# A change to a kernel

A Trainium2 kernel in Tile for eight cores. Each change is traced through the code before it is run; then its result is given, and at the end why.

## The inputs

From the reference program:

~~~python
kernel_name = 'mk_recurrent_d1_jaxref_r8_78caa7'
~~~

The reference program's inputs, by name, type and shape, before any split over the cores:

~~~text
L0_attn_hidden_states: bfloat16 [2, 1024, 512]
L0_attn_in_proj_w: bfloat16 [10304, 512]
L0_attn_conv_weight: bfloat16 [6144, 4]
L0_attn_conv_bias: bfloat16 [6144]
L0_attn_dt_bias: bfloat16 [64]
L0_attn_A_log: bfloat16 [64]
L0_attn_D: bfloat16 [64]
L0_attn_norm_weight: bfloat16 [4096]
L0_attn_out_proj_w: bfloat16 [512, 4096]
L0_ffn_lora_A: bfloat16 [8, 16, 512]
L0_ffn_lora_B: bfloat16 [8, 512, 16]
L0_ffn_W: bfloat16 [512, 512]
L0_ffn_bias: bfloat16 [512]
L0_ffn_lora_weights: bfloat16 [8]
~~~

## The kernel

This version passes the check below.

~~~python
from contextlib import ExitStack
import concourse.bass as bass
from concourse import mybir
from concourse.kernels.custom_comms.mesh import (
    tile_mesh_allgather_device,
    tile_mesh_reducescatter_device,
)
dt = mybir.dt
ALU = mybir.AluOpType
AF = mybir.ActivationFunctionType
BF = dt.bfloat16
F32 = dt.float32
ALL = ("core_a", "core_b", "hbm")
RG = [list(range(8))]
B, L, DM = 2, 1024, 512
NBLK, CPB, Q = 4, 4, 128
LOG_FLOOR = -87.0
NEG = -30000.0
def input_shard_spec():
    return {
        "L0_attn_dt_bias": (ALL,),
        "L0_attn_A_log": (ALL,),
        "L0_attn_D": (ALL,),
        "L0_attn_norm_weight": (ALL,),
        "L0_attn_out_proj_w": (None, ALL),
        "L0_ffn_lora_B": (None, ALL, None),
        "L0_ffn_W": (ALL, None),
        "L0_ffn_bias": (ALL,),
    }
def kernel(tc, ins, outs):
    nc = tc.nc
    V, S, G, T = nc.vector, nc.scalar, nc.gpsimd, nc.tensor
    X = ins["L0_attn_hidden_states"]
    W = ins["L0_attn_in_proj_w"]
    CW, CB_ = ins["L0_attn_conv_weight"], ins["L0_attn_conv_bias"]
    out = outs[0]
    pid = nc.partition_id()
    ET = mybir.EngineType
    with ExitStack() as es:
        cp = es.enter_context(tc.sbuf_pool(name="const", bufs=1))
        wp = es.enter_context(tc.sbuf_pool(name="work", bufs=2))
        kp = es.enter_context(tc.sbuf_pool(name="chunk", bufs=3))
        pmm = es.enter_context(tc.psum_pool(name="pmm", bufs=4))
        psm = es.enter_context(tc.psum_pool(name="psm", bufs=1))
        py = es.enter_context(tc.psum_pool(name="py", bufs=1))
        pos = es.enter_context(tc.psum_pool(name="pos", bufs=1))
        pto = es.enter_context(tc.psum_pool(name="pto", bufs=1))
        xs = [cp.tile([128, CPB, DM], BF, name=f"xs{n}") for n in range(NBLK)]
        xT = [cp.tile([128, CPB * 4, Q], BF, name=f"xT{n}") for n in range(NBLK)]
        wT = {nm: cp.tile([128, 4, r], BF, name=f"wT{nm}") for nm, r in (("c", 128), ("b", 128), ("x", 512), ("z", 512))}
        hb = cp.tile([128, 6, 2, 3 + L], BF, name="hb")
        Gt = cp.tile([128, 16, 128], BF, name="Gt")
        R = cp.tile([128, 8, CPB, 128], BF, name="R")
        ones = cp.tile([128, 128], BF, name="ones")
        mh = cp.tile([128, 4], F32, name="mh")
        ident = cp.tile([128, 128], BF, name="ident")
        triu = cp.tile([128, 128], BF, name="triu")
        tril = cp.tile([128, 128], BF, name="tril")
        diag = cp.tile([128, 4, 3, 128], BF, name="diag")
        gm = cp.tile([128, 63], BF, name="gm")
        wdf = cp.tile([128, 4, 72], BF, name="wdf")
        Aneg = cp.tile([128, 8], F32, name="Aneg")
        woT = cp.tile([128, 4, DM], BF, name="woT")
        xcol = cp.tile([128, 16, 64], BF, name="xcol")
        Sst = [cp.tile([128, 512], BF, name=f"Sst{i}") for i in range(2)]
        blk = [dict() for _ in range(NBLK)]
        ck = [dict() for _ in range(16)]
        def load_x(n, c0, c1, eng):
            b, hf = divmod(n, 2)
            eng.dma_start(out=xs[n][:, c0:c1],
                          in_=X[b, hf * 512 + c0 * 128:hf * 512 + c1 * 128, :].rearrange("(c p) d -> p c d", p=128))
        def load_wT(nm, off, rows):
            nc.sync.dma_start_transpose(wT[nm][:], W[bass.ds(pid * rows + off, rows), :])
        def small(name, shape, src, eng):
            t = cp.tile(shape, BF, name=name)
            eng.dma_start(out=t[:], in_=src)
            return t
        bc128 = lambda k, w: ins[k][:].unsqueeze(0).broadcast_to([128, w])
        def pool_diag():
            for bk in range(4):
                G.tensor_tensor(out=diag[:, bk], in0=ident[:].unsqueeze(1).broadcast_to([128, 3, 128]),
                                in1=cwx[:, bk, 1:4].unsqueeze(2).broadcast_to([128, 3, 128]), op=ALU.mult)
        def pool_mask():
            G.affine_select(out=gm[:], in_=ones[:, 0:63], compare_op=ALU.is_ge, fill=0.0, base=-2,
                            pattern=[[-2, 63]], channel_multiplier=1)
            for cmp, fill, base, pat, cm in (
                    (ALU.is_ge, 0.0, 0, [[0, 8], [1, 128]], -2),
                    (ALU.is_ge, 0.0, 1, [[0, 8], [-1, 128]], 2),
                    (ALU.not_equal, 1.0, -64, [[-1, 8], [0, 128]], 1),
                    (ALU.not_equal, 1.0, -72, [[-1, 8], [0, 128]], 1)):
                G.affine_select(out=R[:, :, 0, :], in_=R[:, :, 0, :], compare_op=cmp, fill=fill, base=base, pattern=pat, channel_multiplier=cm)
        def prep_small_weights():
            lbT = cp.tile([128, 64], BF, name="lbT")
            pl = psm.tile([128, 512], BF, name="psm")
            T.transpose(pl[:, 0:64], lbs[:].rearrange("o n r -> o (n r)"), ident[0:64, 0:64])
            S.copy(out=lbT[:], in_=pl[:, 0:64])
            pw = pmm.tile([128, 512], F32, name="pmm")
            pwv = pw[:, 0:288].rearrange("p (k o) -> p k o", k=4)
            for k in range(4):
                ks = slice(k * 128, (k + 1) * 128)
                T.matmul(pwv[:, k, 8:72], lhsT=wf_n[:, ks], rhs=ident[0:64, 0:64], start=True, stop=False)
                T.matmul(pwv[:, k, 8:72], lhsT=la_n[:, ks], rhs=lbT[:], start=False, stop=True)
                T.matmul(pwv[:, k, 0:8], lhsT=wdt_n[:, ks], rhs=ident[0:8, 0:8], start=True, stop=True)
            S.copy(out=wdf[:], in_=pwv)
        def ln_stats(n, cs):
            w = len(cs)
            st = wp.tile([128, w, 6], F32, name=f"st{w}")
            mv = wp.tile([128, w, 2], F32, name=f"mv{w}")
            rs = wp.tile([128, w], F32, name=f"rs{w}")
            for i, c in enumerate(cs):
                V.bn_stats(out=st[:, i], in_=xs[n][:, c])
                V.bn_aggr(out=mv[:, i], in_=st[:, i])
            V.tensor_scalar(out=rs[:], in0=mv[:, :, 1], scalar1=1e-5, scalar2=None, op0=ALU.add)
            G.tensor_tensor(out=rs[:], in0=rs[:], in1=mh[:, 0:w], op=ALU.pow)
            return n, cs, mv, rs
        def ln_apply(n, cs, mv, rs):
            for i, c in enumerate(cs):
                V.tensor_scalar(out=xs[n][:, c], in0=xs[n][:, c], scalar1=mv[:, i, 0:1], scalar2=rs[:, i:i + 1],
                                op0=ALU.subtract, op1=ALU.mult)
            c0, c1 = cs[0], cs[-1] + 1
            nc.sync.dma_start_transpose(xT[n][:, c0 * 4:c1 * 4], xs[n][:, c0:c1].rearrange("p c d -> p (c d)"))
        def xTk(n, k):
            return xT[n][:].rearrange("p (c k) t -> p c k t", k=4)[:, :, k, :]
        def dtffn(n):
            d = blk[n]
            d["v"] = cp.tile([128, CPB, 8], F32, name=f"dtv{n}")
            d["fpre"] = cp.tile([128, CPB, 64], F32, name=f"fpre{n}")
            p = psm.tile([128, 512], F32, name="psm")
            pv = p[:, 0:288].rearrange("p (c o) -> p c o", c=CPB)
            for c in range(CPB):
                for k in range(4):
                    T.matmul(pv[:, c, :], lhsT=xT[n][:, c * 4 + k, :], rhs=wdf[:, k, :], start=(k == 0), stop=(k == 3))
            V.tensor_tensor(out=d["v"][:], in0=pv[:, :, 0:8],
                            in1=dtb[:].unsqueeze(1).broadcast_to([128, CPB, 8]), op=ALU.add)
            V.tensor_tensor(out=d["fpre"][:], in0=pv[:, :, 8:72],
                            in1=fb[:].unsqueeze(1).broadcast_to([128, CPB, 64]), op=ALU.add)
        def nle():
            S.preload_act_table_set("natural_log_exp_and_others")
        def D_neg(n):
            d = blk[n]
            d["na"] = na = cp.tile([128, CPB, 8], F32, name=f"dtna{n}")
            V.scalar_tensor_tensor(out=na[:], in0=d["v"][:], scalar=-1.0, in1=d["v"][:], op0=ALU.mult, op1=ALU.min)
        def D_chain(n):
            d = blk[n]
            mk = lambda nm, t=F32: cp.tile([128, CPB, 8], t, name=f"{nm}{n}")
            v, na = d["v"], d["na"]
            S.activation(out=na[:], in_=na[:], func=AF.Exp)
            S.activation(out=na[:], in_=na[:], func=AF.Ln, bias=1.0)
            d["dt"] = dtp = mk("dtp")
            V.scalar_tensor_tensor(out=dtp[:], in0=v[:], scalar=0.0, in1=na[:], op0=ALU.max, op1=ALU.add)
            da = mk("da")
            V.tensor_tensor(out=da[:], in0=dtp[:], in1=Aneg[:].unsqueeze(1).broadcast_to([128, CPB, 8]), op=ALU.mult)
            V.tensor_scalar(out=da[:], in0=da[:], scalar1=LOG_FLOOR, scalar2=None, op0=ALU.max)
            d["dah"] = dah = cp.tile([128, 2, CPB, 8], BF, name=f"dah{n}")
            V.tensor_copy(out=dah[:, 0], in_=da[:])
            V.tensor_tensor(out=dah[:, 1], in0=da[:], in1=dah[:, 0], op=ALU.subtract)
            d["ldt"] = ldt = mk("ldt")
            V.tensor_scalar(out=ldt[:], in0=dtp[:], scalar1=1e-18, scalar2=None, op0=ALU.max)
        def D_ldt(n):
            S.activation(out=blk[n]["ldt"][:], in_=blk[n]["ldt"][:], func=AF.Ln)
        def D_cums(n):
            d = blk[n]
            p = psm.tile([128, 512], F32, name="psm")
            dah = d["dah"]
            W8 = CPB * 8
            for i, m in enumerate((triu, tril, ones)):
                for j in range(2):
                    T.matmul(p[:, i * W8:(i + 1) * W8], lhsT=m[:], rhs=dah[:, j].rearrange("p c h -> p (c h)"),
                             start=(j == 0), stop=(j == 1))
            cv = p[:, 0:W8].rearrange("p (c h) -> p c h", c=CPB)
            gs = Gt[:, n * CPB:(n + 1) * CPB]
            q = d["ldt"]
            V.scalar_tensor_tensor(out=q[:], in0=cv, scalar=-1.0, in1=q[:], op0=ALU.mult, op1=ALU.add)
            V.tensor_scalar(out=gs[:, :, 96:104], in0=cv, scalar1=-1.0, scalar2=None, op0=ALU.mult)
            V.scalar_tensor_tensor(out=gs[:, :, 104:112], in0=cv, scalar=-1.0, in1=gs[:, :, 96:104],
                                   op0=ALU.mult, op1=ALU.subtract)
            V.tensor_copy(out=gs[:, :, 64:72], in_=q[:])
            V.tensor_tensor(out=gs[:, :, 72:80], in0=q[:], in1=gs[:, :, 64:72], op=ALU.subtract)
            d["ewd"] = ewd = cp.tile([128, 3, CPB, 8], F32, name=f"ewd{n}")
            S.activation(out=ewd[:].rearrange("p a c h -> p (a c h)"), in_=p[:, 0:3 * W8], func=AF.Exp)
            d["wdt"] = wdt = cp.tile([128, CPB, 8], BF, name=f"wdt{n}")
            V.tensor_tensor(out=wdt[:], in0=ewd[:, 1], in1=d["dt"][:], op=ALU.mult)
            d["dec"] = dec = cp.tile([128, CPB, 8], BF, name=f"dec{n}")
            V.tensor_copy(out=dec[:], in_=ewd[:, 2])
        def segT(n):
            d = blk[n]
            p = psm.tile([128, CPB, 128], BF, name="psm")
            for c in range(CPB):
                T.transpose(p[:, c, :], Gt[:, n * CPB + c, :], ident[:])
            d["ls"] = ls = wp.tile([128, CPB, 128], BF, name="ls")
            V.tensor_copy(out=ls[:], in_=p[:])
            for i in range(2):
                nc.sync.dma_start(out=R[80 + i:81 + i], in_=ls[96 + 8 * i:104 + 8 * i])
            d["Lm"] = wp.tile([128, CPB, 8, 128], BF, name="Lm")
        def seg(n, q):
            d = blk[n]
            c, i = divmod(q, 2)
            p = pmm.tile([128, 512], F32, name="pmm")
            T.matmul(p[:].rearrange("p (h t) -> p h t", h=4), lhsT=d["ls"][0:82, c, :], rhs=R[0:82, i * 4:(i + 1) * 4, c, :],
                     start=True, stop=True)
            S.activation(out=d["Lm"][:, c, i * 4:(i + 1) * 4, :].rearrange("p h t -> p (h t)"), in_=p[:], func=AF.Exp)
        def inproj(n, i, eng=None):
            b, base = n // 2, (n % 2) * 512
            nm, col = ("x", i) if i < 4 else (("b", 0) if i == 4 else ("c", 0))
            p = pmm.tile([128, 512], F32, name="pmm")
            for k in range(4):
                T.matmul(p[:].rearrange("p (c t) -> p c t", c=CPB), lhsT=wT[nm][:, k, col * 128:(col + 1) * 128],
                         rhs=xTk(n, k), start=(k == 0), stop=(k == 3))
            o = hb[:, i, b, 3 + base:3 + base + 512]
            if eng is V:
                V.tensor_copy(out=o, in_=p[:])
            else:
                S.copy(out=o, in_=p[:])
        def tap0(n, bk):
            b, base = n // 2, (n % 2) * 512
            if "h0" not in blk[n]:
                blk[n]["h0"] = wp.tile([128, 4, 512], BF, name="h0")
            V.tensor_scalar(out=blk[n]["h0"][:, bk], in0=hb[:, bk, b, base:base + 512], scalar1=cwx[:, bk, 0:1],
                            scalar2=cbx[:, bk:bk + 1], op0=ALU.mult, op1=ALU.add)
        def convbc(n, i):
            b, base = n // 2, (n % 2) * 512
            w, bias = (cwB, cbB) if i == 4 else (cwC, cbC)
            blk[n][f"cv{i}"] = a = wp.tile([128, 512], F32, name=f"cacc{i}")
            for k in range(4):
                src = hb[:, i, b, base + k:base + k + 512]
                if k == 0:
                    V.tensor_scalar(out=a[:], in0=src, scalar1=w[:, 0:1], scalar2=bias[:], op0=ALU.mult, op1=ALU.add)
                else:
                    V.scalar_tensor_tensor(out=a[:], in0=src, scalar=w[:, k:k + 1], in1=a[:], op0=ALU.mult, op1=ALU.add)
        def silubc(n):
            d = blk[n]
            for i, nm in ((4, "Bch"), (5, "Cch")):
                d[nm] = t = wp.tile([128, CPB, 128], BF, name=nm)
                S.activation(out=t[:].rearrange("p c t -> p (c t)"), in_=d[f"cv{i}"][:], func=AF.Silu)
            d["g"] = g = wp.tile([128, CPB, 64], BF, name="g")
            S.activation(out=g[:], in_=d["fpre"][:], func=AF.Silu)
        def btok(n):
            d = blk[n]
            p = psm.tile([128, CPB, 128], BF, name="psm")
            for c in range(CPB):
                T.transpose(p[:, c, :], d["Bch"][:, c, :], ident[:])
            d["Btok"] = t = wp.tile([128, CPB, 128], BF, name="Btok")
            V.tensor_copy(out=t[:], in_=p[:])
        ph = lambda ap: ap.rearrange("s (p h) -> s p h", h=8)
        bc = lambda ap: ap.unsqueeze(1).broadcast_to([128, 64, 8])
        def convx(i):
            n, c = divmod(i, CPB)
            b, base = n // 2, (n % 2) * 512
            p = pmm.tile([128, 512], F32, name="pmm")
            pv = p[:].rearrange("s (p h) -> s h p", h=8)
            o = base + c * 128
            for bk in range(4):
                for k in range(4):
                    lt = blk[n]["h0"][:, bk, c * 128:(c + 1) * 128] if k == 0 else hb[:, bk, b, o + k:o + k + 128]
                    T.matmul(pv[:, 2 * bk:2 * bk + 2, :], lhsT=lt, rhs=ident[:] if k == 0 else diag[:, bk, k - 1, :],
                             start=(k == 0), stop=(k == 3))
            ck[i]["x"] = x = kp.tile([128, 512], BF, name="xc")
            S.activation(out=x[:], in_=p[:], func=AF.Silu)
        def zproj(i):
            n, c = divmod(i, CPB)
            p = pmm.tile([128, 512], F32, name="pmm")
            for k in range(4):
                T.matmul(p[:], lhsT=xT[n][:, c * 4 + k, :], rhs=wT["z"][:, k, :], start=(k == 0), stop=(k == 3))
            ck[i]["sz"] = sz = kp.tile([128, 512], BF, name="sz")
            S.activation(out=sz[:], in_=p[:], func=AF.Silu)
        def xD(i):
            e = ck[i]
            e["xD"] = y = kp.tile([128, 512], BF, name="xD")
            G.tensor_tensor(out=ph(y[:]), in0=ph(e["x"][:]), in1=bc(Db[:]), op=ALU.mult)
        def xw(i):
            n, c = divmod(i, CPB)
            if n % 2 == 1 and c == CPB - 1:
                return
            e = ck[i]
            e["xw"] = y = kp.tile([128, 512], BF, name="xw")
            G.tensor_tensor(out=ph(y[:]), in0=ph(e["x"][:]), in1=bc(blk[n]["wdt"][:, c, :]), op=ALU.mult)
        def cb(i):
            n, c = divmod(i, CPB)
            d, e = blk[n], ck[i]
            p = psm.tile([128, 512], F32, name="psm")
            T.matmul(p[:, 0:128], lhsT=d["Bch"][:, c, :], rhs=d["Cch"][:, c, :], start=True, stop=True)
            cbm = kp.tile([128, 128], BF, name="cbm")
            V.tensor_tensor(out=cbm[:], in0=p[:, 0:128], in1=triu[:], op=ALU.mult)
            M = d["Lm"][:, c]
            V.tensor_tensor(out=M, in0=M, in1=cbm[:].unsqueeze(1).broadcast_to([128, 8, 128]), op=ALU.mult)
        def yoff(i):
            n, c = divmod(i, CPB)
            e = ck[i]
            if n % 2 == 0 and c == 0:
                e["t2"] = e["xD"]
                return
            p = pos.tile([128, 512], F32, name="pos")
            T.matmul(p[:], lhsT=blk[n]["Cch"][:, c, :], rhs=Sst[n // 2][:], start=True, stop=True)
            t1 = kp.tile([128, 512], BF, name="t1")
            V.tensor_tensor(out=ph(t1[:]), in0=ph(p[:]), in1=bc(blk[n]["ewd"][:, 0, c, :]), op=ALU.mult)
            e["t2"] = t = kp.tile([128, 512], BF, name="t2")
            (V if i == 15 else G).tensor_tensor(out=t[:], in0=t1[:], in1=e["xD"][:], op=ALU.add)
        def state(i):
            n, c = divmod(i, CPB)
            e = ck[i]
            St = Sst[n // 2]
            if n % 2 == 1 and c == CPB - 1:
                return
            p = pos.tile([128, 512], F32, name="pos")
            T.matmul(p[:], lhsT=blk[n]["Btok"][:, c, :], rhs=e["xw"][:], start=True, stop=True)
            if n % 2 == 0 and c == 0:
                V.tensor_copy(out=St[:], in_=p[:])
            else:
                sd = kp.tile([128, 512], BF, name="sd")
                V.tensor_tensor(out=ph(sd[:]), in0=ph(St[:]), in1=bc(blk[n]["dec"][:, c, :]), op=ALU.mult)
                V.tensor_tensor(out=St[:], in0=p[:], in1=sd[:], op=ALU.add)
        def ydiag(i):
            n, c = divmod(i, CPB)
            e = ck[i]
            p = py.tile([128, 512], F32, name="py")
            pv = ph(p[:])
            xv = ph(e["x"][:])
            for h in range(8):
                T.matmul(pv[:, :, h], lhsT=blk[n]["Lm"][:, c, h, :], rhs=xv[:, :, h], start=True, stop=True)
            e["y"] = y = kp.tile([128, 512], BF, name="y")
            V.tensor_tensor(out=y[:].rearrange("s (h p) -> s p h", h=8), in0=pv, in1=ph(e["t2"][:]), op=ALU.add)
            e["yz"] = yz = kp.tile([128, 512], BF, name="yz")
            V.tensor_tensor(out=yz[:], in0=y[:], in1=e["sz"][:], op=ALU.mult)
        def ynorm(i):
            e = ck[i]
            sq = cp.tile([128, 512], BF, name="sq")
            ss = kp.tile([128, 1], F32, name="ss")
            S.activation(out=sq[:], in_=e["y"][:], func=AF.Square, accum_out=ss[:])
            V.tensor_scalar(out=ss[:], in0=ss[:], scalar1=1.0 / 512, scalar2=1e-5, op0=ALU.mult, op1=ALU.add)
            e["rr"] = rr = kp.tile([128, 1], F32, name="rr")
            G.tensor_tensor(out=rr[:], in0=ss[:], in1=mh[:, 0:1], op=ALU.pow)
        def yT(i):
            e = ck[i]
            p = pto.tile([128, 4, 128], BF, name="pto")
            for k in range(4):
                T.transpose(p[:, k, :], e["yz"][:, k * 128:(k + 1) * 128], ident[:])
            e["yT"] = t = kp.tile([128, 4, 128], BF, name="yT")
            V.tensor_copy(out=t[:], in_=p[:])
        def outp(i):
            e = ck[i]
            p = pto.tile([128, 512], F32, name="pto")
            for k in range(4):
                T.matmul(p[:], lhsT=e["yT"][:, k, :], rhs=woT[:, k, :], start=(k == 0), stop=(k == 3))
            j, o = piece_of[i]
            if o == 0:
                po_t[j] = wp.tile([128, len(pieces[j]), DM], BF, name="po")
            S.activation(out=po_t[j][:, o, :], in_=p[:], func=AF.Copy, scale=e["rr"][:])
        pieces = [range(0, 4), range(4, 8), range(8, 12), range(12, 15), range(15, 16)]
        piece_of = {}
        for j, r in enumerate(pieces):
            for i in r:
                piece_of[i] = (j, i - r[0])
        po_t = {}
        xch = {}
        def rscat(j):
            r = pieces[j]
            xch[j] = s = cp.tile([128, len(r), 64], BF, name=f"rsout{j}")
            tile_mesh_reducescatter_device(tc, s[:], po_t[j][:], "R p c (S f) -> S p c f", sizes={"S": 8}, replica_groups=RG)
        def gather(j):
            r = pieces[j]
            w = len(r)
            n, c0 = divmod(r[0], CPB)
            o = cp.tile([128, w, 64], BF, name=f"o{j}")
            V.tensor_tensor(out=o[:], in0=xch[j][:], in1=blk[n]["g"][:, c0:c0 + w], op=ALU.mult)
            V.tensor_tensor(out=o[:], in0=o[:], in1=xcol[:, r[0]:r[0] + w, :], op=ALU.add)
            f = wp.tile([128, w, 8, 64], BF, name="f")
            tile_mesh_allgather_device(tc, f[:], o[:], "R p c f -> S p c R f", replica_groups=RG)
            b, t0 = n // 2, (n % 2) * 512 + c0 * 128
            nc.sync.dma_start(out=out[b, t0:t0 + w * 128, :].rearrange("(c p) d -> p c d", p=128),
                              in_=f[:].rearrange("p c r f -> p c (r f)"))
        start = tc.manual_schedule(engines={ET.PE, ET.Activation, ET.Pool, ET.SP, ET.DVE})
        start.__enter__()
        load_x(0, 0, 2, nc.sync)
        load_x(0, 2, 4, nc.scalar)
        load_wT("c", 9216, 128)
        load_wT("b", 8192, 128)
        load_wT("x", 4096, 512)
        lb_n = small("lb_n", [64, 8, 16], ins["L0_ffn_lora_B"][:, :, :].rearrange("n o r -> o n r"), S)
        lw_b = small("lw_b", [64, 8], ins["L0_ffn_lora_weights"][:].unsqueeze(0).broadcast_to([64, 8]), S)
        wf_n = small("wf_n", [64, DM], ins["L0_ffn_W"][:, :], S)
        la_n = small("la_n", [128, DM], ins["L0_ffn_lora_A"][:, :, :].rearrange("n r d -> (n r) d"), S)
        wdt_n = small("wdt_n", [8, DM], W[bass.ds(pid * 8 + 10240, 8), :], S)
        load_x(1, 0, 4, nc.scalar)
        dtb = small("dtb", [128, 8], bc128("L0_attn_dt_bias", 8), S)
        alog = small("alog", [128, 8], bc128("L0_attn_A_log", 8), S)
        fb = small("fb", [128, 64], bc128("L0_ffn_bias", 64), S)
        cwC = small("cwC", [128, 4], CW[bass.ds(pid * 128 + 5120, 128), :], G)
        cbC = small("cbC", [128, 1], CB_[bass.ds(pid * 128 + 5120, 128)].unsqueeze(1), G)
        cwB = small("cwB", [128, 4], CW[bass.ds(pid * 128 + 4096, 128), :], G)
        V.memset(ones[:], 1.0)
        V.memset(mh[:], -0.5)
        V.memset(hb[:, :, :, 0:3], 0.0)
        V.memset(R[:, :, 0, :], NEG)
        V.memset(Gt[:].rearrange("p c k -> p (c k)").bitcast(dt.uint32), 0)
        V.memset(Gt[:, :, 80:82], -1.0)
        G.affine_select(out=ident[:], in_=ones[:], compare_op=ALU.is_equal, fill=0.0, base=0,
                        pattern=[[-1, 128]], channel_multiplier=1)
        cbB = small("cbB", [128, 1], CB_[bass.ds(pid * 128 + 4096, 128)].unsqueeze(1), G)
        cwx = small("cwx", [128, 4, 4], CW[bass.ds(pid * 512, 512), :].rearrange("(b p) k -> p b k", p=128), G)
        a = ln_stats(0, (0, 1))
        b_ = ln_stats(0, (2, 3))
        ln_apply(*a)
        ln_apply(*b_)
        load_wT("z", 0, 512)
        lbs = cp.tile([64, 8, 16], BF, name="lbs")
        V.scalar_tensor_tensor(out=lbs[:], in0=lb_n[:], scalar=2.0,
                               in1=lw_b[:].unsqueeze(2).broadcast_to([64, 8, 16]), op0=ALU.mult, op1=ALU.mult)
        G.affine_select(out=triu[:], in_=ones[:], compare_op=ALU.is_ge, fill=0.0, base=0,
                        pattern=[[1, 128]], channel_multiplier=-1)
        G.affine_select(out=tril[:], in_=ones[:], compare_op=ALU.is_gt, fill=0.0, base=0,
                        pattern=[[-1, 128]], channel_multiplier=1)
        pool_mask()
        l1 = ln_stats(1, (0, 1, 2, 3))
        nle()
        V.tensor_scalar(out=Aneg[:], in0=alog[:], scalar1=80.0, scalar2=None, op0=ALU.min)
        prep_small_weights()
        S.activation(out=Aneg[:], in_=Aneg[:], func=AF.Exp)
        inproj(0, 5)
        V.tensor_copy(out=Gt[:, :, 0:63], in_=gm[:].unsqueeze(1).broadcast_to([128, 16, 63]))
        V.tensor_scalar(out=Aneg[:], in0=Aneg[:], scalar1=-1.0, scalar2=None, op0=ALU.mult)
        dtffn(0)
        D_neg(0)
        inproj(0, 4)
        ln_apply(*l1)
        load_x(2, 0, 4, nc.sync)
        load_x(3, 0, 4, nc.sync)
        D_chain(0)
        inproj(0, 0)
        D_ldt(0)
        cbx = small("cbx", [128, 4], CB_[bass.ds(pid * 512, 512)].rearrange("(b p) -> p b", p=128), G)
        convbc(0, 5)
        inproj(0, 1)
        D_cums(0)
        for c in range(1, CPB):
            V.tensor_copy(out=R[:, :, c, :], in_=R[:, :, 0, :])
        inproj(0, 2)
        segT(0)
        nc.sync.dma_start_transpose(woT[:], ins["L0_attn_out_proj_w"][:, :])
        inproj(0, 3)
        pool_diag()
        dtffn(1)
        D_neg(1)
        convbc(0, 4)
        Db = small("Db", [128, 8], bc128("L0_attn_D", 8), nc.sync)
        nw = small("nw", [128, 4], ins["L0_attn_norm_weight"][:].rearrange("(b p) -> p b", p=128), nc.sync)
        for b in range(2):
            nc.sync.dma_start(out=xcol[:, b * 8:(b + 1) * 8, :],
                              in_=X[b, :, bass.ds(pid * 64, 64)].rearrange("(c p) o -> p c o", p=128))
        inproj(1, 5)
        D_chain(1)
        inproj(1, 4)
        D_ldt(1)
        seg(0, 0)
        seg(0, 1)
        for bk in range(4):
            tap0(0, bk)
        seg(0, 2)
        D_cums(1)
        inproj(1, 0)
        seg(0, 3)
        seg(0, 4)
        inproj(1, 1)
        seg(0, 5)
        seg(0, 6)
        seg(0, 7)
        silubc(0)
        l2 = ln_stats(2, (0, 1, 2, 3))
        start.__exit__(None, None, None)
        es.enter_context(tc.manual_schedule(engines={ET.PE, ET.Activation, ET.Pool, ET.SP, ET.DVE}))
        fill = {0: [(1, 2)], 1: [(1, 3)], 2: [(2, 5)], 3: [(2, 4), (2, 0)],
                4: [(2, 1)], 5: [(2, 2)], 6: [(2, 3)], 7: [(3, 5), (3, 4)],
                8: [(3, 0)], 9: [(3, 1)], 10: [(3, 2)], 11: [(3, 3)]}
        for s in range(18):
            n, c = divmod(s, CPB)
            i, j, k = s, s - 1, s - 2
            A = i < 16
            Bc = 0 <= j < 16
            Cc = 0 <= k < 16
            nx = n + 1 if A and n + 1 < NBLK else None
            nd = n + 2 if A and n + 2 < NBLK else None
            fl = fill.get(s, [])
            ex = nx is not None and c == 3
            if A:
                convx(i)
                if c == 0:
                    btok(n)
                cb(i)
                xD(i)
            if ex:
                zproj(i)
                silubc(nx)
                nle()
                sg = [(lambda q=q: seg(nx, q)) for q in range(8)]
            else:
                sg = []
            pop = lambda m: [sg.pop(0)() for _ in range(min(m, len(sg)))]
            pop(2)
            if Bc:
                yoff(j)
                pop(1)
                ydiag(j)
            if A:
                xw(i)
            if ex and nd:
                D_neg(nd)
                D_chain(nd)
            pop(1)
            if Bc:
                state(j)
            if Cc:
                yT(k)
            for q in fl[:1]:
                inproj(*q, eng=V if ex else None)
            if A and not ex:
                zproj(i)
            pop(1)
            if ex and nd:
                D_ldt(nd)
            if Cc:
                outp(k)
            pop(1)
            if Bc:
                ynorm(j)
            if ex and nd:
                D_cums(nd)
            pop(1)
            for q in fl[1:]:
                inproj(*q, eng=V if ex else None)
            pop(1)
            if nx:
                if c == 1:
                    convbc(nx, 5)
                if c == 2:
                    segT(nx)
                    convbc(nx, 4)
                if c == 3:
                    for bk in range(4):
                        tap0(nx, bk)
            if nd and c == 2:
                dtffn(nd)
            if s == 0:
                ln_apply(*l2)
                for q in range(4):
                    V.tensor_scalar(out=woT[:, q, :], in0=woT[:, q, :], scalar1=nw[:, q:q + 1], scalar2=None, op0=ALU.mult)
                l3 = ln_stats(3, (0, 1, 2, 3))
            if s == 1:
                ln_apply(*l3)
            if Cc:
                for jj, r in enumerate(pieces):
                    if jj < 4:
                        if k == r[-1]:
                            rscat(jj)
                        if k == r[-1] + 1:
                            gather(jj)
        rscat(4)
        gather(4)
~~~

## The check

Each version is built for the chip and then run in the instruction-level simulator with its race detector on. The run must end, and the outputs must be finite and agree with the reference within bounds. A version can fail by a data race, a semaphore race, a deadlock, NaN or inf, wrong values, a read of memory that it has not written, or a refusal by the build. The simulator fills memory that was never written with NaN and refuses most reads of bytes that still belong to an earlier tile. Tile gives a tile its slot at its first write; tiles of one tag take their slots in the order in which the code first writes them, while other ready work may be reordered; a deadlock over slots is found when the kernel is built.

## Change 1, to the kernel above

~~~diff
--- before.py
+++ after.py
@@ -217,11 +217,13 @@
                 blk[n]["h0"] = wp.tile([128, 4, 512], BF, name="h0")
             V.tensor_scalar(out=blk[n]["h0"][:, bk], in0=hb[:, bk, b, base:base + 512], scalar1=cwx[:, bk, 0:1],
                             scalar2=cbx[:, bk:bk + 1], op0=ALU.mult, op1=ALU.add)
-        def convbc(n, i):
+        def convbc(n, i, ks=range(4)):
             b, base = n // 2, (n % 2) * 512
             w, bias = (cwB, cbB) if i == 4 else (cwC, cbC)
-            blk[n][f"cv{i}"] = a = wp.tile([128, 512], F32, name=f"cacc{i}")
-            for k in range(4):
+            if 0 in ks:
+                blk[n][f"cv{i}"] = wp.tile([128, 512], F32, name=f"cacc{i}")
+            a = blk[n][f"cv{i}"]
+            for k in ks:
                 src = hb[:, i, b, base + k:base + k + 512]
                 if k == 0:
                     V.tensor_scalar(out=a[:], in0=src, scalar1=w[:, 0:1], scalar2=bias[:], op0=ALU.mult, op1=ALU.add)
@@ -293,8 +295,14 @@
             T.matmul(p[:], lhsT=blk[n]["Cch"][:, c, :], rhs=Sst[n // 2][:], start=True, stop=True)
             t1 = kp.tile([128, 512], BF, name="t1")
             V.tensor_tensor(out=ph(t1[:]), in0=ph(p[:]), in1=bc(blk[n]["ewd"][:, 0, c, :]), op=ALU.mult)
+            if not (n % 2 == 1 and c == CPB - 1):
+                e["sd"] = sd = kp.tile([128, 512], BF, name="sd")
             e["t2"] = t = kp.tile([128, 512], BF, name="t2")
             (V if i == 15 else G).tensor_tensor(out=t[:], in0=t1[:], in1=e["xD"][:], op=ALU.add)
+        def sdec(i):
+            n, c = divmod(i, CPB)
+            if "sd" in ck[i]:
+                V.tensor_tensor(out=ph(ck[i]["sd"][:]), in0=ph(Sst[n // 2][:]), in1=bc(blk[n]["dec"][:, c, :]), op=ALU.mult)
         def state(i):
             n, c = divmod(i, CPB)
             e = ck[i]
@@ -306,9 +314,7 @@
             if n % 2 == 0 and c == 0:
                 V.tensor_copy(out=St[:], in_=p[:])
             else:
-                sd = kp.tile([128, 512], BF, name="sd")
-                V.tensor_tensor(out=ph(sd[:]), in0=ph(St[:]), in1=bc(blk[n]["dec"][:, c, :]), op=ALU.mult)
-                V.tensor_tensor(out=St[:], in0=p[:], in1=sd[:], op=ALU.add)
+                V.tensor_tensor(out=St[:], in0=p[:], in1=e["sd"][:], op=ALU.add)
         def ydiag(i):
             n, c = divmod(i, CPB)
             e = ck[i]
@@ -317,6 +323,10 @@
             xv = ph(e["x"][:])
             for h in range(8):
                 T.matmul(pv[:, :, h], lhsT=blk[n]["Lm"][:, c, h, :], rhs=xv[:, :, h], start=True, stop=True)
+            e["p"] = pv
+        def ysum(i):
+            e = ck[i]
+            pv = e["p"]
             e["y"] = y = kp.tile([128, 512], BF, name="y")
             V.tensor_tensor(out=y[:].rearrange("s (h p) -> s p h", h=8), in0=pv, in1=ph(e["t2"][:]), op=ALU.add)
             e["yz"] = yz = kp.tile([128, 512], BF, name="yz")
@@ -470,6 +480,7 @@
         fill = {0: [(1, 2)], 1: [(1, 3)], 2: [(2, 5)], 3: [(2, 4), (2, 0)],
                 4: [(2, 1)], 5: [(2, 2)], 6: [(2, 3)], 7: [(3, 5), (3, 4)],
                 8: [(3, 0)], 9: [(3, 1)], 10: [(3, 2)], 11: [(3, 3)]}
+        bcw = ([(5, (0, 1, 2))], [(5, (3,)), (4, (0, 1))], [(4, (2, 3))], [])
         for s in range(18):
             n, c = divmod(s, CPB)
             i, j, k = s, s - 1, s - 2
@@ -480,62 +491,57 @@
             nd = n + 2 if A and n + 2 < NBLK else None
             fl = fill.get(s, [])
             ex = nx is not None and c == 3
+            sg = [(lambda q=q: seg(nx, q)) for q in range(8)] if ex else []
+            pop = lambda m: [sg.pop(0)() for _ in range(min(m, len(sg)))]
+            if Bc:
+                yoff(j)
+                ydiag(j)
             if A:
-                convx(i)
                 if c == 0:
                     btok(n)
                 cb(i)
+                convx(i)
+                xw(i)
                 xD(i)
+            if Bc:
+                sdec(j)
+                ysum(j)
+                state(j)
             if ex:
                 zproj(i)
-                silubc(nx)
                 nle()
-                sg = [(lambda q=q: seg(nx, q)) for q in range(8)]
-            else:
-                sg = []
-            pop = lambda m: [sg.pop(0)() for _ in range(min(m, len(sg)))]
-            pop(2)
-            if Bc:
-                yoff(j)
-                pop(1)
-                ydiag(j)
-            if A:
-                xw(i)
+            if Cc:
+                yT(k)
+            if nx:
+                for q in bcw[c]:
+                    convbc(nx, *q)
+                if c in (1, 2, 3):
+                    for bk in ((0,), (1,), (2, 3))[c - 1]:
+                        tap0(nx, bk)
             if ex and nd:
                 D_neg(nd)
                 D_chain(nd)
-            pop(1)
-            if Bc:
-                state(j)
-            if Cc:
-                yT(k)
-            for q in fl[:1]:
-                inproj(*q, eng=V if ex else None)
             if A and not ex:
                 zproj(i)
+            if Cc:
+                outp(k)
+            if Bc:
+                ynorm(j)
             pop(1)
             if ex and nd:
                 D_ldt(nd)
-            if Cc:
-                outp(k)
-            pop(1)
-            if Bc:
-                ynorm(j)
+            for q in fl[:1]:
+                inproj(*q, eng=V if ex else None)
+            pop(2)
             if ex and nd:
                 D_cums(nd)
-            pop(1)
+            pop(2)
             for q in fl[1:]:
                 inproj(*q, eng=V if ex else None)
-            pop(1)
-            if nx:
-                if c == 1:
-                    convbc(nx, 5)
-                if c == 2:
-                    segT(nx)
-                    convbc(nx, 4)
-                if c == 3:
-                    for bk in range(4):
-                        tap0(nx, bk)
+            pop(8)
+            if nx and c == 2:
+                segT(nx)
+                silubc(nx)
             if nd and c == 2:
                 dtffn(nd)
             if s == 0:
~~~

### Trace

1. The hunks in order.
   - `convbc` takes `ks`. The tile of tag `cacc4`/`cacc5` is made when 0 is in `ks` and is otherwise taken from `blk[n]`.
   - `yoff` makes tile `sd` (kp, 3 slots) and the new `sdec` writes it. `state` reads `e["sd"]`.
   - `ydiag` keeps its py view in `e["p"]`. `ysum` does the two V adds/multiplies.
   - `bcw` spreads the B/C conv taps over c = 0, 1, 2.
   - The loop body is reordered: `yoff`/`ydiag` go before `cb`/`convx`; `silubc(nx)` moves from c=3 to the end of c=2; `tap0` is spread over c = 1, 2, 3 and moves ahead of the `inproj` fills; the `seg` pops are regrouped.

2. `convbc` pieces. With nx=1, s=0 gives taps 0,1,2 of i=5. s=1 gives tap 3 of i=5 and taps 0,1 of i=4. s=2 gives taps 2,3 of i=4. Each i's first call holds k=0, so `blk[n]["cv5"]` and `blk[n]["cv4"]` exist before later calls. Four taps are applied to each, in order, on V. `convbc(0, 5)` and `convbc(0, 4)` use the default `range(4)`. The inputs `inproj(1,5)` and `inproj(1,4)` sit in the start section; (2,5) is at s=2, (2,4) at s=3 and use begins at s=4; (3,5) and (3,4) are at s=7 and use begins at s=8. All precede.

3. `sd`. Does `state` ever read a missing key? For j=0 and j=8, `yoff` returns early and `state` takes the copy branch. For j=7 and j=15, no tile is made and `state` returns. For j=1, `yoff(1)` makes it, `sdec(1)` writes it from `Sst[0]` and `dec`, and `state(1)` reads it. `Sst` is overwritten only after `sdec` and the `yoff` matmul in code order. The operands are those of the removed lines, SBUF bf16 on V. Closed.

4. py has one slot. `ydiag(j)` writes it, `ysum(j)` reads it in the same trip, and the next `ydiag` comes a trip later. Between them `cb` uses psm, `convx` uses pmm and `yoff`/`state` use pos. `ysum` waits on nothing that needs py, so no cycle is formed. `t2` for j=1 comes from `yoff(1)`, `sz` from `zproj(1)` in the earlier trip.

5. `silubc(nx)` at c=2. At s=2 it needs `cv5` and `cv4` of block 1, finished at s=1 and s=2, and `fpre` from `dtffn(1)` in the start section. At s=6 it needs `fpre2`, from `dtffn(2)` at s=2. At s=10, `fpre3` comes from s=6. `Btok` uses it at s=4, 8, 12. All bytes are there.

6. Can the slots of `g` (wp, 2) block? `g(2)` is first written at s=6 and needs the slot of `g(0)`. The last reader of `g(0)` is `gather(0)` at k=4, which is also s=6, after `silubc` in the text. ACT therefore waits for a V multiply written later. That multiply needs `rscat(0)`, issued at s=5, and the V work before it in s=6. Between `silubc(2)` and the gather stands only `dtffn(3)`, whose V adds depend on PE and psm, and psm is freed by V's own `ls` copy. None of it waits on the `g` write, so other engines can proceed and the cycle does not close on the printed lines. s=10 with `g(3)`, `g(1)` and `gather(1)` is the same. What `manual_schedule` does beyond per-engine order is not printed, so a small doubt stays.

7. Other slots. `Bch(2)` at s=6 takes the slot of `Bch(0)`, last read by `cb(3)` at s=3. `Cch(0)` is last read by `yoff(3)` at s=4. `h0(2)` at s=5 takes that of block 0, last read by `convx(3)` at s=3. `Lm(2)` is written from s=7 and `Lm(0)` is last read by `ydiag(3)` at s=4. All are released earlier.

8. The `seg` pops at c=3: 1 + 2 + 2 + 8 covers all eight. `segT(nx)` at c=2 has written `ls` and asked for the DMAs into R rows 80 and 81 before them, and seg of the previous block ended a block earlier. The next `cb` reads `Lm` a trip later. Closed.

9. Now `tap0`, which needs `hb[:, bk]` of the block. The subsets are bk 0 at c=1, bk 1 at c=2, bk 2 and 3 at c=3.
   - Block 1: (1,0) and (1,1) are in the start section, (1,2) at s=0, (1,3) at s=1; taps at s=1, 2, 3. Written first.
   - Block 2: (2,0) at s=3, (2,1) at s=4, (2,2) at s=5, (2,3) at s=6; taps at s=5, 6, 7. Written first.
   - Block 3: (3,0) at s=8, (3,1) at s=9, (3,2) at s=10, against taps at s=9, 10, 11. But `11: [(3, 3)]` lies in the same trip as `tap0(3, 3)`.

10. Which comes first at s=11? The new text runs `tap0(nx, bk)` in the `if nx:` block right after `yT(k)`, and only later, after the first `pop(1)`, `for q in fl[:1]: inproj(*q, ...)`. In the removed text `tap0` stood after both fill loops. So `tap0(3,3)` now precedes `inproj(3,3)`, for every schedule: both ops are V work (`eng=V if ex`), and the dependency recorded is only that the later write waits for the read.

11. Which bytes? n=3 gives b=1, base=512. `tap0` reads `hb[:, 3, 1, 512:1024]`. `inproj(2,3)` wrote columns 3 to 514, and `inproj(3,3)` writes 515 to 1026. The memset covers columns 0 to 2 only. Columns 515 to 1023, 509 of 512, have no writer before the read. `hb` is one const tile already partly written, so it is not another tile's slot and a tile-level refusal does not apply; the bytes hold the fill, NaN.

12. Follow it. `h0[:, 3]` of block 3 becomes NaN from its fourth column on. `convx(12)` uses it as `lhsT` for k=0, so the conv sum, the SiLU, `xw`, `ydiag` and the output for chunks 12 to 15 are NaN.

13. Weighing: the slot order of `g` is possible trouble but finds no cycle. The early `tap0(3,3)` is certain on every schedule. It is a read of unwritten bytes, expected to show as NaN in V's result and then in the output, with the plain label of an unwritten read as second choice.

Verdict before the run: it produces NaN or inf (chance of passing: 4 in 100).

### Result

The version read memory that it had not written, or went out of bounds.

~~~text
concourse.bass_interp.WorkerFailure: Worker process crashed during simulation: 1 (exit code 1), 2 (exit code 1), 4 (exit code 1), 5 (exit code 1), 6 (exit code 1), 7 (exit code 1), 8 (exit code 1)
Worker 1 raised RuntimeError: Attempt to read data for sbuf tensor hb_137 (id: 18) accessed memory that's partially uninitialized
(The other workers' errors are in this exception's `raised`, and on stderr.)
~~~

## Trying a fix

Steps 9 to 11 found it: `hb_137` is `hb`, and "partially uninitialized" fits columns 515 to 1023, read by `tap0(3, 3)` before `inproj(3, 3)` writes them at s=11. A repair must put that tap behind the fills; bk 0 to 2 have earlier writers.

~~~diff
--- before.py
+++ after.py
@@ -517,5 +517,5 @@
                     convbc(nx, *q)
                 if c in (1, 2, 3):
-                    for bk in ((0,), (1,), (2, 3))[c - 1]:
+                    for bk in ((0,), (1,), (2,))[c - 1]:
                         tap0(nx, bk)
             if ex and nd:
@@ -540,4 +540,6 @@
                 inproj(*q, eng=V if ex else None)
             pop(8)
+            if ex:
+                tap0(nx, 3)
             if nx and c == 2:
                 segT(nx)
~~~

At s=11 the V copy of `inproj(3, 3)` now precedes `tap0(3, 3)`, and `convx(12)` still follows a trip later. Blocks 1 and 2 get the same four taps. No tile is added, and `h0` is still first written at c=1. The simulation started, so the slot order of `g` passed the build. What remains is a race or a wrong value that the early stop hid; no line read shows one. Chance of passing: 88 in 100.

The patched version passed the check.

The run confirms that `tap0(nx, 3)` behind the fill loops is enough for the check; the patched version was not run on a chip. The patch cures the fault. It gives up the early place of the bk 3 tap for all three blocks, though blocks 1 and 2 had that input written at s=1 and s=6, so for them the move was not needed. The rest of the change stays as it was, and the printed code shows no other tap ahead of its writer.

## Why change 1 failed

The deciding rule is that program order sets the direction of a dependency: Tile makes a later write wait for an earlier read, and never makes that earlier read wait for the later write. The order of the two calls is in the code, and the message reports the read of unwritten bytes. Before the change, `tap0` stood below both fill loops, and that place alone put `tap0(3, 3)` behind the last fill of block 3.

A chip would be harmed: by the code, the tap would take whatever those SBUF bytes held, giving wrong values in the k=0 conv term of chunks 12 to 15 (not run).

The trace in hindsight. Steps 9 to 11 decided the case, by setting the place of the tap in its trip against that of the fill. The forecast outcome was not right: step 11 rightly says that the bytes hold the fill and belong to no earlier tile, but it does not ask whether the read itself is refused, and step 13 ranks NaN first with an unwritten read second. The run stopped at the read, so NaN never travelled to the output as step 12 follows it. The doubt in step 6 about the slots of `g` is settled: the patched version keeps `silubc(nx)` at c=2 and passes.

To carry over. When a reader moves ahead of a fill table's writes in a software-pipelined loop, compare trip and place within the trip for every block; here only the last block's last fill shared its trip with the tap.
